# Two graph convolutions, then masked graph attention with residual layer norms

A Trainium2 kernel in raw Bass, and a series of changes to it. Each change is traced through the code, then its result is given.

The kernel splits most fp32 matmul operands into a high and a low F32R part and builds most products from three matmuls, first in two `convolution` layers and then in `attention`. Most engines walk the same software pipeline of static steps around a `Fori` loop, and SBUF and PSUM slots are reused by index modulo two, four, eight or sixteen. In `attention` a chunk t (256 in all, eight per row tile) goes from PE scores to VectorE's masked `tensor_tensor_reduce`, ScalarE's `Exp`, the GpSimd multiply by the adjacency, and PE's transposes and accumulation. Each row tile ends with a division, a residual add and a layer norm on VectorE, its rstd from GpSimd, and SP stores it. Within each function, order between engines comes from explicit semaphores, most of them counted per step, chunk or row tile.

## The inputs

The reference program's inputs, by name, type and shape:

~~~text
x: float32 [4096, 256]
adj: float32 [4096, 4096]
L0_gnn_W1: float32 [512, 256]
L0_gnn_W2: float32 [512, 256]
L1_gnn_W: float32 [256, 256]
L1_gnn_U: float32 [256, 256]
~~~

## The kernel

This version passes the check below.

~~~python
from contextlib import ExitStack
import concourse.bass as bass
from concourse import mybir
F32 = mybir.dt.float32
F32R = mybir.dt.float32r
BF16 = mybir.dt.bfloat16
ALU = mybir.AluOpType
ACT = mybir.ActivationFunctionType
AX = mybir.AxisListType
ds = bass.ds
P = 128
N = 4096
D = 256
FT = D // P
ROWS = 512
NB = N // ROWS
NT = N // P
TPB = ROWS // P
STEPS = 16
RAW = 4
CH = 512
NC = N // CH
HI, LO = 0, 1
EPS = 1e-5
BIG = 1e30
def is_static(v):
    return isinstance(v, int)
def convolution(nc, layer, keep, adjT, src_dram, x_rows, hT_dram, x1_dram):
    first = layer == 1
    node = keep["X"] if first else keep["H"]
    made = keep["H"] if first else keep["X"]
    W, WA, ident = keep["W"][layer], keep["WA"], keep["ident"]
    with ExitStack() as ctx:
        def sb(name, shape, dt):
            return ctx.enter_context(nc.sbuf_tensor(f"{name}{layer}", shape, dt))
        def ps(name):
            return ctx.enter_context(nc.psum_tensor(f"{name}{layer}", [P, 512], F32))
        def sem(name):
            return ctx.enter_context(nc.semaphore(f"{name}{layer}"))
        raw = sb("adj_raw", [P, RAW, 2 * ROWS], F32)
        adj = sb("adj_parts", [P, 2, 2, 2, ROWS], F32R)
        agg = sb("agg_parts", [P, FT, 2, ROWS], F32R)
        src = sb("src_parts", [P, FT, 2, ROWS], F32R)
        src_raw = sb("src_raw", [P, FT, ROWS], F32)
        outT = sb("outT", [P, FT, ROWS], F32)
        aggP = [ps("aggP0"), ps("aggP1")]
        projP = [ps("projP0"), ps("projP1")]
        turnP = [ps("turnP0"), ps("turnP1")]
        raw_in = [sem(f"raw_in{i}_") for i in range(RAW)]
        adj_hi, adj_lo, adj_used = sem("adj_hi"), sem("adj_lo"), sem("adj_used")
        agg0_done, agg_hi, agg_lo = sem("agg0_done"), sem("agg_hi"), sem("agg_lo")
        src_in, src_hi, src_lo = sem("src_in"), sem("src_hi"), sem("src_lo")
        proj_done, turn_done = sem("proj_done"), sem("turn_done")
        outT_ready, outT_out = sem("outT_ready"), sem("outT_out")
        made_hi, made_lo = sem("made_hi"), sem("made_lo")
        if not first:
            xn = sb("x_rows", [P, 2, D], F32)
            y = sb("y", [P, 2, D], F32)
            x1 = sb("x1", [P, 2, D], F32)
            stats, mv = sb("stats", [P, 2, 6], F32), sb("mv", [P, 2, 2], F32)
            veps, rstd = sb("veps", [P, 2, 1], F32), sb("rstd", [P, 2, 1], F32)
            tick = sb("tick", [P, 1], F32)
            x_in = [sem("x_in0_"), sem("x_in1_")]
            x1_out = [sem("x1_out0_"), sem("x1_out1_")]
            y_ready, stats_ready, mv_ready = sem("y_ready"), sem("stats_ready"), sem("mv_ready")
            veps_ready, rstd_ready, x1_ready = sem("veps_ready"), sem("rstd_ready"), sem("x1_ready")
            x1T_hi, x1T_lo, att_done = sem("x1T_hi"), sem("x1T_lo"), sem("att_done")
        LAG = 1 if first else 2
        def walk(eng, step):
            for b in range(2):
                for j in range(STEPS):
                    step(b, j)
            with eng.Fori(2, NB) as b:
                for j in range(STEPS):
                    step(b, j)
            for b in range(NB, NB + LAG):
                for j in range(STEPS):
                    step(b, j)
        def live(b):
            return not is_static(b) or 0 <= b < NB
        block = ctx.enter_context(nc.Block())
        @block.sync
        def _(sp):
            def step(b, j):
                e = b - 1
                if live(b):
                    g = STEPS * b + j
                    if not is_static(b) or g >= RAW:
                        sp.wait_ge(adj_lo, g - RAW + 1)
                    sp.dma_start(raw[:, j % RAW, :], adjT[ds(g, 1), :, :].rearrange("o p n -> (o p) n"))\
                        .then_inc(raw_in[j % RAW], 16)
                if not live(e):
                    return
                if j == 0:
                    if not is_static(e) or e >= 1:
                        sp.wait_ge(src_lo, e)
                    sp.dma_start(src_raw[:, :, :].rearrange("p f n -> p (f n)"),
                                 src_dram[ds(e, 1), :, :].rearrange("o p n -> (o p) n")).then_inc(src_in, 16)
                if not first and j in (1, 3, 5, 7):
                    k = j // 2
                    n = TPB * e + k
                    if not is_static(e) or n >= 2:
                        sp.wait_ge(y_ready, n - 1)
                    sp.dma_start(xn[:, k % 2, :], x_rows[ds(n, 1), :, :].rearrange("o p n -> (o p) n"))\
                        .then_inc(x_in[k % 2], 16)
            walk(sp, step)
        @block.gpsimd
        def _(pool):
            if first:
                return
            with pool.Fori(0, NB) as e:
                for k in range(TPB):
                    n = TPB * e + k
                    pool.wait_ge(veps_ready, n + 1)
                    nc.gpsimd.tensor_tensor(rstd[:, k % 2, :], veps[:, k % 2, :], keep["neg_half"][:, :],
                                            ALU.pow).then_inc(rstd_ready, 1)
        @block.scalar
        def _(act):
            def step(b, j):
                e = b - 1
                if live(b):
                    g = STEPS * b + j
                    act.wait_ge(raw_in[j % RAW], 16 * (STEPS // RAW * b + j // RAW + 1))
                    if not is_static(b) or g >= 2:
                        act.wait_ge(adj_used, g - 1)
                    nc.scalar.activation(adj[:, j % 2, HI, :, :],
                                         raw[:, j % RAW, :].rearrange("p (t n) -> p t n", t=2),
                                         ACT.Copy).then_inc(adj_hi, 1)
                if not first and j == 2 and live(b - 2):
                    w = b - 2
                    for r in range(2):
                        act.wait_ge(att_done, 2 * w + r + 1)
                        nc.scalar.activation(made[:, ds(TPB * w + 2 * r, 2), HI, :],
                                             projP[r][:, :].rearrange("p (t n) -> p t n", t=2),
                                             ACT.Copy).then_inc(made_hi, 1)
                if not live(e):
                    return
                if j == 0:
                    for f in range(FT):
                        if f == 0:
                            act.wait_ge(agg0_done, e + 1)
                        else:
                            act.wait_ge(adj_used, STEPS * (e + 1))
                        if not is_static(e) or e >= 1:
                            act.wait_ge(proj_done, (2 if first else TPB) * e)
                        nc.scalar.activation(agg[:, f, HI, :], aggP[f][:, :], ACT.Copy).then_inc(agg_hi, 1)
                if j == 3:
                    act.wait_ge(src_in, 16 * (e + 1))
                    if not first and (not is_static(e) or e >= 1):
                        act.wait_ge(att_done, 2 * e)
                    nc.scalar.activation(src[:, :, HI, :], src_raw[:, :, :], ACT.Copy).then_inc(src_hi, 1)
                if first:
                    if j in (8, 9):
                        f = j - 8
                        act.wait_ge(proj_done, 2 * e + f + 1)
                        if not is_static(e) or e >= 1:
                            act.wait_ge(turn_done, 2 * e)
                            act.wait_ge(outT_out, 16 * e)
                        nc.scalar.activation(outT[:, f, :], projP[f][:, :], ACT.Relu).then_inc(outT_ready, 1)
                    if j == 10:
                        act.wait_ge(outT_ready, 2 * e + 2)
                        act.dma_start(hT_dram[ds(e, 1), :, :].rearrange("o p n -> (o p) n"),
                                      outT[:, :, :].rearrange("p f n -> p (f n)")).then_inc(outT_out, 16)
                    if j == 12:
                        for r in range(2):
                            act.wait_ge(turn_done, 2 * e + r + 1)
                            nc.scalar.activation(made[:, ds(TPB * e + 2 * r, 2), HI, :],
                                                 turnP[r][:, :].rearrange("p (t n) -> p t n", t=2),
                                                 ACT.Copy).then_inc(made_hi, 1)
                else:
                    if j in (7, 9, 11, 13):
                        k = (j - 7) // 2
                        n = TPB * e + k
                        act.wait_ge(x1_ready, n + 1)
                        act.dma_start(x1_dram[ds(n, 1), :, :].rearrange("o p n -> (o p) n"), x1[:, k % 2, :])\
                            .then_inc(x1_out[k % 2], 16)
                    if j == 14:
                        act.wait_ge(turn_done, TPB * e + TPB)
                        if not is_static(e) or e >= 1:
                            act.wait_ge(outT_out, 16 * e)
                            act.wait_ge(x1T_lo, e)
                        for f in range(FT):
                            nc.scalar.activation(outT[:, f, :], turnP[f][:, :], ACT.Copy).then_inc(outT_ready, 1)
                        act.wait_ge(outT_ready, 2 * e + 2)
                        act.wait_ge(proj_done, TPB * e + TPB)
                        nc.scalar.activation(src[:, :, HI, :], outT[:, :, :], ACT.Copy).then_inc(x1T_hi, 1)
                        act.dma_start(hT_dram[ds(e, 1), :, :].rearrange("o p n -> (o p) n"),
                                      outT[:, :, :].rearrange("p f n -> p (f n)")).then_inc(outT_out, 16)
            walk(act, step)
            act.wait_ge(outT_out, 16 * NB)
            if not first:
                for s in range(2):
                    act.wait_ge(x1_out[s], 16 * NT // 2)
        @block.vector
        def _(dve):
            def low(out, value, high):
                return nc.vector.tensor_tensor(out, value, high, ALU.subtract)
            def step(b, j):
                e = b - 1
                if live(b):
                    g = STEPS * b + j
                    dve.wait_ge(adj_hi, g + 1)
                    low(adj[:, j % 2, LO, :, :], raw[:, j % RAW, :].rearrange("p (t n) -> p t n", t=2),
                        adj[:, j % 2, HI, :, :].bitcast(F32)).then_inc(adj_lo, 1)
                if not first and j == 2 and live(b - 2):
                    w = b - 2
                    for r in range(2):
                        dve.wait_ge(made_hi, 2 * w + r + 1)
                        low(made[:, ds(TPB * w + 2 * r, 2), LO, :],
                            projP[r][:, :].rearrange("p (t n) -> p t n", t=2),
                            made[:, ds(TPB * w + 2 * r, 2), HI, :].bitcast(F32)).then_inc(made_lo, 1)
                if not live(e):
                    return
                if j == 0:
                    for f in range(FT):
                        dve.wait_ge(agg_hi, 2 * e + f + 1)
                        low(agg[:, f, LO, :], aggP[f][:, :], agg[:, f, HI, :].bitcast(F32)).then_inc(agg_lo, 1)
                if j == 3:
                    dve.wait_ge(src_hi, e + 1)
                    low(src[:, :, LO, :], src_raw[:, :, :], src[:, :, HI, :].bitcast(F32)).then_inc(src_lo, 1)
                if first:
                    if j == 12:
                        for r in range(2):
                            dve.wait_ge(made_hi, 2 * e + r + 1)
                            low(made[:, ds(TPB * e + 2 * r, 2), LO, :],
                                turnP[r][:, :].rearrange("p (t n) -> p t n", t=2),
                                made[:, ds(TPB * e + 2 * r, 2), HI, :].bitcast(F32)).then_inc(made_lo, 1)
                    return
                if j in (5, 7, 9, 11):
                    k = (j - 5) // 2
                    n, s = TPB * e + k, k % 2
                    dve.wait_ge(proj_done, n + 1)
                    dve.wait_ge(x_in[s], 16 * (TPB // 2 * e + k // 2 + 1))
                    nc.vector.scalar_tensor_tensor(out=y[:, s, :], in0=projP[s][:, 0:D], scalar=0.0,
                                                   in1=xn[:, s, :], op0=ALU.max, op1=ALU.add).then_inc(y_ready, 1)
                    dve.wait_ge(y_ready, n + 1)
                    nc.vector.bn_stats(stats[:, s, :], y[:, s, :]).then_inc(stats_ready, 1)
                    dve.wait_ge(stats_ready, n + 1)
                    nc.vector.memset(tick[:, :], 0.0)
                    nc.vector.bn_aggr(mv[:, s, :], stats[:, s, :]).then_inc(mv_ready, 1)
                    dve.wait_ge(mv_ready, n + 1)
                    nc.vector.tensor_scalar_add(veps[:, s, :], mv[:, s, 1:2], EPS).then_inc(veps_ready, 1)
                if j in (6, 8, 10, 12):
                    k = (j - 6) // 2
                    n, s = TPB * e + k, k % 2
                    dve.wait_ge(rstd_ready, n + 1)
                    if not is_static(e) or n >= 2:
                        dve.wait_ge(x1_out[s], 16 * (TPB // 2 * e + k // 2))
                        dve.wait_ge(turn_done, n - 1)
                    nc.vector.tensor_scalar(x1[:, s, :], y[:, s, :], mv[:, s, 0:1], rstd[:, s, :],
                                            ALU.subtract, ALU.mult).then_inc(x1_ready, 1)
                if j == 15:
                    dve.wait_ge(x1T_hi, e + 1)
                    low(src[:, :, LO, :], outT[:, :, :], src[:, :, HI, :].bitcast(F32)).then_inc(x1T_lo, 1)
            walk(dve, step)
        @block.tensor
        def _(pe):
            def three(out, stat, mov, start, stop):
                nc.tensor.matmul(out, stat(HI), mov(HI), start=start, stop=False)
                nc.tensor.matmul(out, stat(HI), mov(LO), start=False, stop=False)
                return nc.tensor.matmul(out, stat(LO), mov(HI), start=False, stop=stop)
            def step(b, j):
                e = b - 1
                if live(b):
                    g = STEPS * b + j
                    pe.wait_ge(adj_lo, g + 1)
                    for f in range(FT):
                        if j == 0 and (not is_static(b) or b >= 1):
                            pe.wait_ge(agg_lo, 2 * e + f + 1)
                        for t in range(2):
                            last = three(aggP[f][:, :],
                                         lambda h: node[:, 2 * j + t, h, f * P:(f + 1) * P],
                                         lambda h: adj[:, j % 2, h, t, :],
                                         j == 0 and t == 0, j == STEPS - 1 and t == 1)
                        if f == 1:
                            last.then_inc(adj_used, 1)
                        elif j == STEPS - 1:
                            last.then_inc(agg0_done, 1)
                if not live(e):
                    return
                if first:
                    if j in (5, 6):
                        o = j - 5
                        pe.wait_ge(agg_lo, 2 * e + 2)
                        pe.wait_ge(src_lo, e + 1)
                        if not is_static(e) or e >= 1:
                            pe.wait_ge(outT_ready, 2 * e - 1 + o)
                        for kt in range(2 * FT):
                            part = src if kt < FT else agg
                            last = three(projP[o][:, :], lambda h: W[:, kt, h, o * P:(o + 1) * P],
                                         lambda h: part[:, kt % FT, h, :], kt == 0, kt == 2 * FT - 1)
                        last.then_inc(proj_done, 1)
                    if j == 10:
                        for r in range(2):
                            pe.wait_ge(outT_ready, 2 * e + 2)
                            if not is_static(e) or e >= 1:
                                pe.wait_ge(made_lo, 2 * e - 1 + r)
                            for q in range(2):
                                for f in range(FT):
                                    i = 2 * r + q
                                    last = nc.tensor.transpose(turnP[r][:, q * D + f * P:q * D + (f + 1) * P],
                                                               outT[:, f, i * P:(i + 1) * P], ident[:, :])
                            last.then_inc(turn_done, 1)
                    return
                if j in (3, 5, 7, 9):
                    k = (j - 3) // 2
                    n = TPB * e + k
                    if k == 0:
                        pe.wait_ge(agg_lo, 2 * e + 2)
                        pe.wait_ge(src_lo, e + 1)
                    if k >= 2:
                        pe.wait_ge(y_ready, n - 1)
                    elif not is_static(e) or e >= 1:
                        pe.wait_ge(made_lo, 2 * e - 1 + k)
                    for kt in range(2 * FT):
                        part = src if kt < FT else agg
                        last = three(projP[k % 2][:, 0:D], lambda h: part[:, kt % FT, h, k * P:(k + 1) * P],
                                     lambda h: W[:, kt, h, :], kt == 0, kt == 2 * FT - 1)
                    last.then_inc(proj_done, 1)
                if j in (6, 8, 10, 12):
                    k = (j - 6) // 2
                    n = TPB * e + k
                    pe.wait_ge(x1_ready, n + 1)
                    if k == 0 and (not is_static(e) or e >= 1):
                        pe.wait_ge(outT_ready, 2 * e)
                    for f in range(FT):
                        last = nc.tensor.transpose(turnP[f][:, k * P:(k + 1) * P],
                                                   x1[:, k % 2, f * P:(f + 1) * P], ident[:, :])
                    last.then_inc(turn_done, 1)
                if j == 15:
                    pe.wait_ge(x1T_lo, e + 1)
                    pe.wait_ge(y_ready, TPB * e + TPB)
                    for r in range(2):
                        for q in range(2):
                            i = 2 * r + q
                            for f in range(FT):
                                last = three(projP[r][:, q * D:(q + 1) * D],
                                             lambda h: src[:, f, h, i * P:(i + 1) * P],
                                             lambda h: WA[:, f, h, :], f == 0, f == FT - 1)
                        last.then_inc(att_done, 1)
            walk(pe, step)
def setup(nc, keep, x_nodes, w1, w2, wa, waT, uT, m_dram):
    with ExitStack() as ctx:
        def sb(name, shape, dt):
            return ctx.enter_context(nc.sbuf_tensor(name, shape, dt))
        def sem(name):
            return ctx.enter_context(nc.semaphore(name))
        XS = 4
        NX = NT // XS
        w_raw = sb("w_raw", [P, 5, FT, D], F32)
        t_raw = sb("t_raw", [P, 2, FT, D], F32)
        z = sb("z", [P, FT, D], F32)
        m = sb("m", [P, FT, D], F32)
        x_raw = sb("x_raw", [P, NX, XS, D], F32)
        zP = ctx.enter_context(nc.psum_tensor("zP", [P, FT, D], F32))
        mP = ctx.enter_context(nc.psum_tensor("mP", [P, FT, D], F32))
        w_in, t_in = sem("w_in"), sem("t_in")
        x_in = [sem(f"x_chunk{i}") for i in range(NX)]
        w_hi, x_hi, z_done, z_ready, m_done, m_ready, m_out = (
            sem(n) for n in ("w_hi", "x_hi", "z_done", "z_ready", "m_done", "m_ready", "m_out"))
        zeroed, done = sem("zeroed"), sem("setup_done")
        W1, W2, WA, X = keep["W"][1], keep["W"][2], keep["WA"], keep["X"]
        block = ctx.enter_context(nc.Block())
        @block.sync
        def _(sp):
            for i in range(NX):
                sp.dma_start(x_raw[:, i, :, :], x_nodes[:, i * XS:(i + 1) * XS, :]).then_inc(x_in[i], 16)
        @block.gpsimd
        def _(pool):
            nc.gpsimd.memset(keep["ident"][:, :], 0.0).then_inc(zeroed, 1)
            nc.gpsimd.memset(keep["neg_half"][:, :], -0.5).then_inc(done, 1)
            pool.wait_ge(zeroed, 1)
            nc.gpsimd.affine_select(out=keep["ident"][:, :], in_=keep["ident"][:, :], compare_op=ALU.not_equal,
                                    fill=1.0, base=0, pattern=[[-1, P]], channel_multiplier=1).then_inc(done, 1)
        @block.scalar
        def _(act):
            act.dma_start(t_raw[:, 0, :, :], waT).then_inc(t_in, 16)
            act.dma_start(t_raw[:, 1, :, :], uT).then_inc(t_in, 16)
            act.dma_start(w_raw[:, 0:2, :, :].rearrange("p a f n -> p (a f) n"), w1).then_inc(w_in, 16)
            act.dma_start(w_raw[:, 2:4, :, :].rearrange("p a f n -> p (a f) n"), w2).then_inc(w_in, 16)
            act.dma_start(w_raw[:, 4, :, :], wa).then_inc(w_in, 16)
            act.wait_ge(w_in, 48)
            nc.scalar.activation(W1[:, :, HI, :], w_raw[:, 0:2, :, :].rearrange("p a f n -> p (a f) n"),
                                 ACT.Copy).then_inc(w_hi, 1)
            nc.scalar.activation(W2[:, :, HI, :], w_raw[:, 2:4, :, :].rearrange("p a f n -> p (a f) n"),
                                 ACT.Copy).then_inc(w_hi, 1)
            nc.scalar.activation(WA[:, :, HI, :], w_raw[:, 4, :, :], ACT.Copy).then_inc(w_hi, 1)
            for i in range(NX):
                act.wait_ge(x_in[i], 16)
                nc.scalar.activation(X[:, i * XS:(i + 1) * XS, HI, :], x_raw[:, i, :, :],
                                     ACT.Copy).then_inc(x_hi, 1)
            act.wait_ge(m_done, 1)
            nc.scalar.activation(m[:, :, :], mP[:, :, :], ACT.Copy).then_inc(m_ready, 1)
            act.wait_ge(m_ready, 1)
            act.dma_start(m_dram, m[:, :, :]).then_inc(m_out, 16)
            act.wait_ge(m_out, 16)
        @block.vector
        def _(dve):
            sub = ALU.subtract
            dve.wait_ge(z_done, 1)
            nc.vector.tensor_copy(z[:, :, :], zP[:, :, :]).then_inc(z_ready, 1)
            dve.wait_ge(w_hi, 3)
            for out, value in ((W1, w_raw[:, 0:2, :, :].rearrange("p a f n -> p (a f) n")),
                               (W2, w_raw[:, 2:4, :, :].rearrange("p a f n -> p (a f) n")),
                               (WA, w_raw[:, 4, :, :])):
                nc.vector.tensor_tensor(out[:, :, LO, :], value, out[:, :, HI, :].bitcast(F32), sub)\
                    .then_inc(done, 1)
            for i in range(NX):
                dve.wait_ge(x_hi, i + 1)
                at = slice(i * XS, (i + 1) * XS)
                nc.vector.tensor_tensor(X[:, at, LO, :], x_raw[:, i, :, :], X[:, at, HI, :].bitcast(F32), sub)\
                    .then_inc(done, 1)
        @block.tensor
        def _(pe):
            pe.wait_ge(t_in, 32)
            for o in range(FT):
                for k in range(FT):
                    last = nc.tensor.matmul(zP[:, o, :], t_raw[:, 1, k, o * P:(o + 1) * P], t_raw[:, 0, k, :],
                                            start=k == 0, stop=k == FT - 1)
            last.then_inc(z_done, 1)
            pe.wait_ge(z_ready, 1)
            for o in range(FT):
                for k in range(FT):
                    last = nc.tensor.matmul(mP[:, o, :], t_raw[:, 0, k, o * P:(o + 1) * P], z[:, k, :],
                                            start=k == 0, stop=k == FT - 1)
            last.then_inc(m_done, 1)
def attention(nc, keep, adj_dram, x1T_dram, x1_dram, m_dram, out):
    H, XT = keep["X"], keep["H"].rearrange("p t h n -> p (t h n)").rearrange("p (f h n) -> p f h n", f=FT, h=2)
    ident = keep["ident"]
    SLOTS = 16
    BODY = 16
    LAST = NT * NC
    with ExitStack() as ctx:
        def sb(name, shape, dt):
            return ctx.enter_context(nc.sbuf_tensor(name, shape, dt))
        def ps(name, shape=(P, 512)):
            return ctx.enter_context(nc.psum_tensor(name, list(shape), F32))
        def sem(name):
            return ctx.enter_context(nc.semaphore(name))
        adj = sb("adj", [P, SLOTS, CH], F32)
        pm = sb("pm", [P, NC, CH], F32)
        bias = sb("bias", [P, 2, CH], BF16)
        turned = sb("turned", [P, 2, 2, CH], F32R)
        M = sb("score_m", [P, FT, 2, D], F32R)
        strip = sb("strip", [P, (2 * NC - 1) * P], BF16)
        q = sb("q", [P, FT, 2, 2 * P], F32R)
        mx, sums = sb("mx", [P, 2, NC], F32), sb("sums", [P, 2, NC], F32)
        mrow, nmax = sb("mrow", [P, 2, 1], F32), sb("nmax", [P, 2, 1], F32)
        rsum, rinv = sb("rsum", [P, 2, 1], F32), sb("rinv", [P, 2, 1], F32)
        tick = sb("tick_att", [P, 1], F32)
        cross = sb("cross", [P, D], F32)
        both = sb("both", [P, D], F32)
        x1 = sb("x1_rows", [P, 2, D], F32)
        y = sb("y_att", [P, D], F32)
        fin = sb("fin", [P, 2, D], F32)
        stats, mv = sb("stats_att", [P, 2, 6], F32), sb("mv_att", [P, 2, 2], F32)
        veps, rstd = sb("veps_att", [P, 2, 1], F32), sb("rstd_att", [P, 2, 1], F32)
        scoreP = [ps(f"scoreP{i}") for i in range(4)]
        turnP = [ps("turn_att0"), ps("turn_att1")]
        accP = ps("accP")
        qP = ps("qP", (P, FT, 2 * P))
        adj_in = [sem(f"adj_in{i}") for i in range(SLOTS // 2)]
        xt_in = [sem(f"xt_in{i}") for i in range(4)]
        x1_in = [sem("x1_in0"), sem("x1_in1")]
        out_sent = [sem("out_sent0"), sem("out_sent1")]
        xt_hi, xt_lo = sem("xt_hi"), sem("xt_lo")
        m_in, m_hi, m_lo, zeroed, strip_ready = (sem(n) for n in ("m_in", "m_hi", "m_lo", "zeroed_strip", "strip_ready"))
        m_raw = pm[:, 0, :].rearrange("p (f n) -> p f n", f=FT)
        q_done, q_hi, q_lo = sem("q_done"), sem("q_hi"), sem("q_lo")
        diag_added, bias_ready = sem("diag_added"), sem("bias_ready")
        scores_done, masked, mrow_ready, nmax_ready = (sem(n) for n in
                                                       ("scores_done", "masked", "mrow_ready", "nmax_ready"))
        exp_done, weighted, turn_done = sem("exp_done"), sem("weighted"), sem("turn_att_done")
        turned_hi, turned_lo, av_done = sem("turned_hi"), sem("turned_lo"), sem("av_done")
        cross_ready, acc_read, rsum_ready, rinv_ready = (sem(n) for n in
                                                         ("cross_ready", "acc_read", "rsum_ready", "rinv_ready"))
        y_ready, stats_ready, mv_ready = sem("y_att_ready"), sem("stats_att_ready"), sem("mv_att_ready")
        veps_ready, rstd_ready, fin_ready = sem("veps_att_ready"), sem("rstd_att_ready"), sem("fin_ready")
        def walk(eng, step, tail=BODY + 1):
            for s in range(BODY):
                step(0, s)
            with eng.Fori(1, NT // 2 - 1) as k:
                for s in range(BODY):
                    step(k, s)
            for s in range(BODY + tail):
                step(NT // 2 - 1 + s // BODY, s % BODY)
        def live(k, s, back):
            return not is_static(k) or 0 <= BODY * k + s - back < LAST
        block = ctx.enter_context(nc.Block())
        @block.sync
        def _(sp):
            def adj_load(k, s8):
                w = SLOTS // 2 * k + s8
                sp.dma_start(adj[:, 2 * s8:2 * s8 + 2, :].rearrange("p c n -> p (c n)"),
                             adj_dram[ds(w, 1), :, :].rearrange("o p n -> (o p) n")).then_inc(adj_in[s8], 16)
            def x1_load(n, s):
                sp.dma_start(x1[:, s, :], x1_dram[ds(n, 1), :, :].rearrange("o p n -> (o p) n"))\
                    .then_inc(x1_in[s], 16)
            def stage(c):
                r = c % 4
                sp.dma_start(adj[:, 8 + 2 * r:10 + 2 * r, :], x1T_dram[c, :, :]
                             .rearrange("p (f n) -> p f n", f=FT)).then_inc(xt_in[r], 16)
            sp.dma_start(m_raw, m_dram).then_inc(m_in, 16)
            stage(0)
            stage(1)
            for s8 in range(4):
                adj_load(0, s8)
                if s8 < 2:
                    stage(2 + s8)
            for c in range(4, NC):
                sp.wait_ge(xt_lo, c - 3)
                stage(c)
            for n in range(2):
                x1_load(n, n)
            for s8 in range(4, 8):
                sp.wait_ge(xt_lo, s8 + 1)
                adj_load(0, s8)
            def store(n, s):
                sp.wait_ge(fin_ready, n + 1)
                sp.dma_start(out[ds(n, 1), :, :].rearrange("o p n -> (o p) n"), fin[:, s, :])\
                    .then_inc(out_sent[s], 16)
            with sp.Fori(1, NT // 2) as k:
                for s8 in range(8):
                    sp.wait_ge(weighted, 16 * k + 2 * s8 - 14)
                    adj_load(k, s8)
                    if s8 == 7:
                        for u in range(2):
                            store(2 * k - 2 + u, u)
                            sp.wait_ge(y_ready, 2 * k - 1 + u)
                            x1_load(2 * k + u, u)
            for n in (NT - 2, NT - 1):
                store(n, n % 2)
            for s in range(2):
                sp.wait_ge(out_sent[s], 16 * NT // 2)
        @block.gpsimd
        def _(pool):
            def diag(k, s, ahead):
                p, s = k + (s + ahead) // BODY, (s + ahead) % BODY
                u, c = s // NC, s % NC
                pool.wait_ge(adj_in[s // 2], 16 * (p + 1))
                col = s * CH + (p % 2) * (2 * P) + u * P
                off = (NC - 1 - c) * P + (p // 2) * P
                at = adj[:, :, :].rearrange("p c n -> p (c n)")[:, ds(col, P)]
                nc.gpsimd.tensor_tensor(at, at, strip[:, ds(off, P)], ALU.add).then_inc(diag_added, 1)
            def step(k, s):
                if live(k, s, 7):
                    t = BODY * k + s - 7
                    a = (s - 7) % BODY
                    pool.wait_ge(exp_done, t + 1)
                    nc.gpsimd.tensor_tensor(pm[:, a % NC, :], pm[:, a % NC, :], adj[:, a, :], ALU.mult)\
                        .then_inc(weighted, 1)
                if live(k, s, -4):
                    diag(k, s, 4)
                if s % NC == 3 and (not is_static(k) or 0 <= 2 * k + s // NC - 2 < NT):
                    n = 2 * k + s // NC - 2
                    r = s // NC
                    pool.wait_ge(veps_ready, n + 1)
                    nc.gpsimd.tensor_tensor(rstd[:, r, :], veps[:, r, :], keep["neg_half"][:, :], ALU.pow)\
                        .then_inc(rstd_ready, 1)
            nc.gpsimd.memset(strip[:, :], 0.0).then_inc(zeroed, 1)
            pool.wait_ge(zeroed, 1)
            mid = strip[:, (NC - 1) * P:NC * P]
            nc.gpsimd.affine_select(out=mid, in_=mid, compare_op=ALU.not_equal, fill=1.0, base=0,
                                    pattern=[[-1, P]], channel_multiplier=1).then_inc(strip_ready, 1)
            pool.wait_ge(strip_ready, 1)
            for s in range(4):
                diag(0, s, 0)
            walk(pool, step)
        @block.scalar
        def _(act):
            def xt_high(c):
                act.wait_ge(xt_in[c % 4], 16 * (c // 4 + 1))
                nc.scalar.activation(XT[:, :, HI, c * CH:(c + 1) * CH],
                                     adj[:, 8 + 2 * (c % 4):10 + 2 * (c % 4), :], ACT.Copy).then_inc(xt_hi, 1)
            def q_high(pair):
                act.wait_ge(q_done, pair + 1)
                nc.scalar.activation(q[:, :, HI, :], qP[:, :, :], ACT.Copy).then_inc(q_hi, 1)
            def step(k, s):
                if is_static(k) and k == 0 and s + 2 < NC:
                    xt_high(s + 2)
                if s == 15 and (not is_static(k) or k + 1 < NT // 2):
                    act.wait_ge(scores_done, BODY * k + BODY)
                    q_high(k + 1)
                if live(k, s, 7):
                    t, a = BODY * k + s - 7, (s - 7) % BODY
                    u, c = a // NC, a % NC
                    if c == 0:
                        m = 2 * k + (s - 7) // NC
                        act.wait_ge(nmax_ready, m + 1)
                    nc.scalar.activation(pm[:, c, :], pm[:, c, :], ACT.Exp, bias=nmax[:, u, :],
                                         accum_out=sums[:, u, c:c + 1]).then_inc(exp_done, 1)
                if live(k, s, 8):
                    t, c = BODY * k + s - 8, s % NC
                    act.wait_ge(turn_done, t + 1)
                    if not is_static(k) or t >= 2:
                        act.wait_ge(av_done, t - 1)
                    nc.scalar.activation(turned[:, c % 2, HI, :], turnP[c % 2][:, :], ACT.Copy)\
                        .then_inc(turned_hi, 1)
                if s % NC == 1 and (not is_static(k) or 0 <= 2 * k + s // NC - 2 < NT):
                    n = 2 * k + s // NC - 2
                    act.wait_ge(av_done, NC * n + NC)
                    if not is_static(k) or n >= 1:
                        act.wait_ge(acc_read, n)
                    nc.scalar.activation(cross[:, :], accP[:, D:2 * D], ACT.Copy).then_inc(cross_ready, 1)
            act.wait_ge(m_in, 16)
            nc.scalar.activation(M[:, :, HI, :], m_raw, ACT.Copy).then_inc(m_hi, 1)
            xt_high(0)
            q_high(0)
            xt_high(1)
            walk(act, step)
        @block.vector
        def _(dve):
            def low(out, value, high):
                return nc.vector.tensor_tensor(out, value, high, ALU.subtract)
            def xt_low(c):
                dve.wait_ge(xt_hi, c + 1)
                low(XT[:, :, LO, c * CH:(c + 1) * CH], adj[:, 8 + 2 * (c % 4):10 + 2 * (c % 4), :],
                    XT[:, :, HI, c * CH:(c + 1) * CH].bitcast(F32)).then_inc(xt_lo, 1)
            def q_low(pair):
                dve.wait_ge(q_hi, pair + 1)
                low(q[:, :, LO, :], qP[:, :, :], q[:, :, HI, :].bitcast(F32)).then_inc(q_lo, 1)
            def mask_bias(k, s, ahead):
                t, a = BODY * k + s + ahead, (s + ahead) % BODY
                if not is_static(k) or t >= 2:
                    dve.wait_ge(masked, t - 1)
                dve.wait_ge(diag_added, t + 1)
                nc.vector.tensor_scalar(bias[:, a % 2, :], adj[:, a, :], 0.0, -BIG, ALU.is_le, ALU.mult)\
                    .then_inc(bias_ready, 1)
            def step(k, s):
                if is_static(k) and k == 0 and s + 2 < NC:
                    xt_low(s + 2)
                if live(k, s, -1):
                    mask_bias(k, s, 1)
                if live(k, s, 0):
                    t, u, c = BODY * k + s, s // NC, s % NC
                    dve.wait_ge(scores_done, t + 1)
                    dve.wait_ge(bias_ready, t + 1)
                    if is_static(k) and t == 0:
                        dve.wait_ge(m_lo, 1)
                    if not is_static(k) or t >= NC:
                        dve.wait_ge(turn_done, t - NC + 1)
                    if not is_static(k) or t >= 1:
                        dve.wait_ge(masked, t)
                    nc.vector.memset(tick[:, :], 0.0)
                    nc.vector.tensor_tensor_reduce(out=pm[:, c, :], in0=scoreP[s % 4][:, :], in1=bias[:, s % 2, :],
                                                   scale=1.0, scalar=-2.0 * BIG, op0=ALU.add, op1=ALU.max,
                                                   accum_out=mx[:, u, c:c + 1]).then_inc(masked, 1)
                    if c == NC - 1:
                        m = 2 * k + u
                        dve.wait_ge(masked, t + 1)
                        nc.vector.reduce_max(mrow[:, u, :], mx[:, u, :], AX.X).then_inc(mrow_ready, 1)
                        dve.wait_ge(mrow_ready, m + 1)
                        nc.vector.tensor_scalar_mul(nmax[:, u, :], mrow[:, u, :], -1.0).then_inc(nmax_ready, 1)
                if s == 15 and (not is_static(k) or k + 1 < NT // 2):
                    q_low(k + 1)
                if live(k, s, 8):
                    t, c = BODY * k + s - 8, s % NC
                    dve.wait_ge(turned_hi, t + 1)
                    low(turned[:, c % 2, LO, :], turnP[c % 2][:, :], turned[:, c % 2, HI, :].bitcast(F32))\
                        .then_inc(turned_lo, 1)
                if s % NC == 1 and (not is_static(k) or 0 <= 2 * k + s // NC - 2 < NT):
                    n, r = 2 * k + s // NC - 2, s // NC
                    dve.wait_ge(cross_ready, n + 1)
                    nc.vector.tensor_tensor(both[:, :], accP[:, 0:D], cross[:, :], ALU.add).then_inc(acc_read, 1)
                    nc.vector.reduce_sum(rsum[:, r, :], sums[:, r, :], AX.X).then_inc(rsum_ready, 1)
                    dve.wait_ge(rsum_ready, n + 1)
                    nc.vector.reciprocal(rinv[:, r, :], rsum[:, r, :]).then_inc(rinv_ready, 1)
                    dve.wait_ge(rinv_ready, n + 1)
                    dve.wait_ge(acc_read, n + 1)
                    dve.wait_ge(x1_in[r], 16 * k)
                    nc.vector.scalar_tensor_tensor(out=y[:, :], in0=both[:, :], scalar=rinv[:, r, :],
                                                   in1=x1[:, r, :], op0=ALU.mult, op1=ALU.add).then_inc(y_ready, 1)
                    dve.wait_ge(y_ready, n + 1)
                    nc.vector.bn_stats(stats[:, r, :], y[:, :]).then_inc(stats_ready, 1)
                    dve.wait_ge(stats_ready, n + 1)
                    nc.vector.memset(tick[:, :], 0.0)
                    nc.vector.bn_aggr(mv[:, r, :], stats[:, r, :]).then_inc(mv_ready, 1)
                    dve.wait_ge(mv_ready, n + 1)
                    nc.vector.tensor_scalar_add(veps[:, r, :], mv[:, r, 1:2], EPS).then_inc(veps_ready, 1)
                if s % NC == 5 and (not is_static(k) or 0 <= 2 * k + s // NC - 2 < NT):
                    n, r = 2 * k + s // NC - 2, s // NC
                    dve.wait_ge(rstd_ready, n + 1)
                    if not is_static(k) or n >= 2:
                        dve.wait_ge(out_sent[r], 16 * (k - 1))
                    nc.vector.tensor_scalar(fin[:, r, :], y[:, :], mv[:, r, 0:1], rstd[:, r, :],
                                            ALU.subtract, ALU.mult).then_inc(fin_ready, 1)
            dve.wait_ge(m_hi, 1)
            low(M[:, :, LO, :], m_raw, M[:, :, HI, :].bitcast(F32)).then_inc(m_lo, 1)
            xt_low(0)
            q_low(0)
            xt_low(1)
            mask_bias(0, 0, 0)
            walk(dve, step)
        @block.tensor
        def _(pe):
            def three(out, stat, mov, start, stop):
                nc.tensor.matmul(out, stat(HI), mov(HI), start=start, stop=False)
                nc.tensor.matmul(out, stat(HI), mov(LO), start=False, stop=False)
                return nc.tensor.matmul(out, stat(LO), mov(HI), start=False, stop=stop)
            def q_pair(pair):
                for o in range(FT):
                    for f in range(FT):
                        last = three(qP[:, o, :], lambda h: M[:, f, h, o * P:(o + 1) * P],
                                     lambda h: XT[:, f, h, ds(2 * P * pair, 2 * P)], f == 0, f == FT - 1)
                last.then_inc(q_done, 1)
            def step(k, s):
                if live(k, s, 0):
                    t, u, c = BODY * k + s, s // NC, s % NC
                    if s == 0:
                        pe.wait_ge(q_lo, k + 1)
                    if is_static(k) and k == 0 and s < NC:
                        pe.wait_ge(xt_lo, s + 1)
                    if not is_static(k) or t >= 4:
                        pe.wait_ge(masked, t - 3)
                    for f in range(FT):
                        last = three(scoreP[s % 4][:, :], lambda h: q[:, f, h, u * P:(u + 1) * P],
                                     lambda h: XT[:, f, h, c * CH:(c + 1) * CH], f == 0, f == FT - 1)
                    last.then_inc(scores_done, 1)
                if s == 13 and (not is_static(k) or k + 1 < NT // 2):
                    pe.wait_ge(q_lo, k + 1)
                    q_pair(k + 1)
                if live(k, s, 8):
                    t, c = BODY * k + s - 8, s % NC
                    pe.wait_ge(weighted, t + 1)
                    if not is_static(k) or t >= 2:
                        pe.wait_ge(turned_lo, t - 1)
                    for i in range(CH // P):
                        last = nc.tensor.transpose(turnP[c % 2][:, i * P:(i + 1) * P],
                                                   pm[:, c, i * P:(i + 1) * P], ident[:, :])
                    last.then_inc(turn_done, 1)
                if live(k, s, 9):
                    t, c = BODY * k + s - 9, (s - 9) % NC
                    pe.wait_ge(turned_lo, t + 1)
                    if c == 0:
                        m = 2 * k + (s - 9) // NC
                        if not is_static(k) or m >= 1:
                            pe.wait_ge(acc_read, m)
                    for i in range(CH // P):
                        j = c * (CH // P) + i
                        at = slice(i * P, (i + 1) * P)
                        nc.tensor.matmul(accP[:, :], turned[:, c % 2, HI, at],
                                         H[:, j, :, :].rearrange("p h n -> p (h n)"),
                                         start=j == 0, stop=False)
                        last = nc.tensor.matmul(accP[:, 0:D], turned[:, c % 2, LO, at], H[:, j, HI, :],
                                                start=False, stop=j == NT - 1)
                    last.then_inc(av_done, 1)
            pe.wait_ge(m_lo, 1)
            pe.wait_ge(xt_lo, 1)
            q_pair(0)
            walk(pe, step)
def build(nc, x_nodes, x_rows, xT, adjT, adjN, w1, w2, wa, waT, uT, out):
    h1T = nc.dram_tensor("h1T", (NB, P, FT * ROWS), F32, kind="Internal").ap()
    x1T = nc.dram_tensor("x1T", (NB, P, FT * ROWS), F32, kind="Internal").ap()
    x1 = nc.dram_tensor("x1d", (NT, P, D), F32, kind="Internal").ap()
    m = nc.dram_tensor("md", (P, FT, D), F32, kind="Internal").ap()
    with ExitStack() as ctx:
        def sb(where, name, shape, dt):
            return where.enter_context(nc.sbuf_tensor(name, shape, dt))
        keep = {
            "X": sb(ctx, "node_x", [P, NT, 2, D], F32R),
            "H": sb(ctx, "node_h", [P, NT, 2, D], F32R),
            "ident": sb(ctx, "ident", [P, P], F32),
            "neg_half": sb(ctx, "neg_half", [P, 1], F32),
        }
        with ExitStack() as both:
            keep["WA"] = sb(both, "wa_parts", [P, FT, 2, D], F32R)
            keep["W"] = {2: sb(both, "w2_parts", [P, 2 * FT, 2, D], F32R)}
            with ExitStack() as one:
                keep["W"][1] = sb(one, "w1_parts", [P, 2 * FT, 2, D], F32R)
                setup(nc, keep, x_nodes, w1, w2, wa, waT, uT, m)
                convolution(nc, 1, keep, adjT, xT, None, h1T, None)
            convolution(nc, 2, keep, adjT, h1T, x_rows, x1T, x1)
        attention(nc, keep, adjN, x1T, x1, m, out)
def kernel(x, adj, L0_gnn_W1, L0_gnn_W2, L1_gnn_W, L1_gnn_U):
    import numpy as np
    import concourse.bacc as bacc
    from concourse.bass_utils import run_bass_kernel_spmd
    x, adj = np.asarray(x), np.asarray(adj)
    tiles = lambda w: np.ascontiguousarray(np.asarray(w).reshape(-1, P, D).transpose(1, 0, 2))
    arrays = {
        "x_nodes": tiles(x),
        "x_rows": x.reshape(NT, P, D),
        "xT": np.ascontiguousarray(x.reshape(NB, ROWS, FT, P).transpose(0, 3, 2, 1)).reshape(NB, P, FT * ROWS),
        "adjT": np.ascontiguousarray(adj.reshape(NB, ROWS, STEPS, 2, P).transpose(0, 2, 4, 3, 1))
        .reshape(NB * STEPS, P, 2 * ROWS),
        "adjN": np.ascontiguousarray(adj.reshape(NT, P, NC // 2, 2 * CH).transpose(0, 2, 1, 3))
        .reshape(NT * NC // 2, P, 2 * CH),
        "w1": tiles(L0_gnn_W1),
        "w2": tiles(L0_gnn_W2),
        "wa": tiles(L1_gnn_W),
        "waT": tiles(np.asarray(L1_gnn_W).T),
        "uT": tiles(np.asarray(L1_gnn_U).T),
    }
    nc = bacc.Bacc("TRN2", target_bir_lowering=False, num_devices=1)
    args = [nc.dram_tensor(n, a.shape, mybir.dt.from_np(a.dtype), kind="ExternalInput").ap()
            for n, a in arrays.items()]
    out = nc.dram_tensor("out", (NT, P, D), F32, kind="ExternalOutput").ap()
    build(nc, *args, out)
    r = run_bass_kernel_spmd(nc, [arrays], core_ids=[0])
    return r.results[0]["out"].reshape(N, D)
~~~

## The check

Each version is built for the chip and then run in the instruction-level simulator with its race detector on. The run must end, and the outputs must be finite and agree with the reference within bounds. A version can fail by a data race (a PSUM bank conflict among them), a semaphore race, a deadlock, NaN or inf, wrong values, a read of memory that it has not written, or a refusal by the build. The simulator fills memory that was never written with NaN and refuses most reads of bytes that still belong to an earlier tile.

## Change 1, to the kernel above

~~~diff
--- before.py
+++ after.py
@@ -639,9 +639,7 @@
                         dve.wait_ge(m_lo, 1)
                     if not is_static(k) or t >= NC:
                         dve.wait_ge(turn_done, t - NC + 1)
-                    if not is_static(k) or t >= 1:
-                        dve.wait_ge(masked, t)
-                    nc.vector.memset(tick[:, :], 0.0)
+                    dve.wait_ge(bias_ready, 1)
                     nc.vector.tensor_tensor_reduce(out=pm[:, c, :], in0=scoreP[s % 4][:, :], in1=bias[:, s % 2, :],
                                                    scale=1.0, scalar=-2.0 * BIG, op0=ALU.add, op1=ALU.max,
                                                    accum_out=mx[:, u, c:c + 1]).then_inc(masked, 1)
~~~

The change drops the wait on masked and the memset of tick ahead of tensor_tensor_reduce and puts a wait for bias_ready to reach 1 there. Two things are to be checked: whether tensor_tensor_reduce is still ordered against earlier VectorE accesses of pm, mx and bias for every t, and whether the instruction is accepted by the build with the waits that now stand directly before it.

At chunk t `tensor_tensor_reduce` writes `pm[:, c, :]` and `mx[:, u, c:c + 1]` and reads `bias[:, s % 2, :]`. VectorE last wrote that pm block at t - 8, and from t = 8 `dve.wait_ge(turn_done, t - NC + 1)` waits for that chunk's transpose, which stands behind `weighted`, `exp_done` and `nmax_ready`, the last raised after VectorE's own wait on `masked`. At t = 0 `m_lo` covers the read of `m_raw` in block 0. The mx element was written at t - 16 and read by `reduce_max`, whose `mrow_ready` VectorE awaited. The bias slot is covered by `dve.wait_ge(bias_ready, t + 1)`. All three are ordered for t = 0 to 255.

The new wait asks `bias_ready` for 1, a constant the line with t + 1 has already passed, so it cannot block. It adds one more wait to a stack, the form that stands before `scalar_tensor_tensor`, and the reduce keeps its operands and `.then_inc(masked, 1)`. The memset of tick that stays, before `bn_aggr`, is closed for each n by `dve.wait_ge(mv_ready, n + 1)`.

Verdict: it passes the check.

Result: the version passed the check.

## Change 2, on top of change 1

~~~diff
--- before.py
+++ after.py
@@ -639,7 +639,7 @@
                         dve.wait_ge(m_lo, 1)
                     if not is_static(k) or t >= NC:
                         dve.wait_ge(turn_done, t - NC + 1)
-                    dve.wait_ge(bias_ready, 1)
+                    nc.vector.memset(tick[:, :], 0.0)
                     nc.vector.tensor_tensor_reduce(out=pm[:, c, :], in0=scoreP[s % 4][:, :], in1=bias[:, s % 2, :],
                                                    scale=1.0, scalar=-2.0 * BIG, op0=ALU.add, op1=ALU.max,
                                                    accum_out=mx[:, u, c:c + 1]).then_inc(masked, 1)
~~~

The change replaces the wait for bias_ready to reach 1 ahead of tensor_tensor_reduce with a memset of tick, without a wait on masked beside it. Two things are to be checked: whether every memset of tick is ordered behind the previous write of tick for all t up to LAST - 1, and whether tensor_tensor_reduce is ordered against earlier accesses of pm, mx and bias.

The memset of tick carries no increment, so its end shows through the increments behind it on VectorE's queue, first the reduce's `masked`. In step t the call `mask_bias(k, s, 1)` waits `masked` for t before the memset, so for t = 1 to 254 the memset of t - 1 has ended. That call runs under `live(k, s, -1)`, which needs t + 1 < `LAST` = 256, so step 255 lacks it. The newest masked wait is then 254, from step 254, and proves chunk 253.

Step 255 still waits `scores_done` for 256, `bias_ready` for 256 and `turn_done` for 248. PE's scores of 255 needed `masked` 252; the 256th `bias_ready` comes from a mask_bias queued ahead of step 254's memset; `turn_done` 248 reaches back to chunk 247 and, through PE's wait for `turned_lo` 246, to VectorE's step 253. The memset of 255 is therefore unordered against the memset of 254, a race on tick. Both write 0.0, so a chip would hold the same bytes; the detector's rule is what breaks.

The reduce itself holds: `turn_done` 248 covers pm block 7, `mrow_ready` 30 covers mx, and `bias_ready` covers bias.

Verdict: it fails with a data race.

Result: the version failed with a data race.

~~~text
RaceCondition: Single-core race (core 0)
WRITE(tick_att) without proper synchronization with prior op WRITE(tick_att) which is DVE instruction #2170, but this WRITE is only synchronized with DVE instructions through #2169.
Prior Instruction I-5252 : DVE Memset wait:S[turn_att_done]>=247 out=[dt.float32@tick_att_set:[[1, 128], [1, 1]]] mode=Const constant=0 
Current Instruction I-5259 : DVE Memset wait:S[turn_att_done]>=248 out=[dt.float32@tick_att_set:[[1, 128], [1, 1]]] mode=Const constant=0 
~~~

## Change 3, to the kernel above

~~~diff
--- before.py
+++ after.py
@@ -519,17 +519,24 @@
                 sp.wait_ge(fin_ready, n + 1)
                 sp.dma_start(out[ds(n, 1), :, :].rearrange("o p n -> (o p) n"), fin[:, s, :])\
                     .then_inc(out_sent[s], 16)
-            with sp.Fori(1, NT // 2) as k:
+            def turnover(n, u):
+                store(n, u)
+                sp.wait_ge(y_ready, n + 1)
+                x1_load(n + 2, u)
+            def pair(k):
                 for s8 in range(8):
                     sp.wait_ge(weighted, 16 * k + 2 * s8 - 14)
                     adj_load(k, s8)
+                    if s8 == 3 and (not is_static(k) or k >= 2):
+                        turnover(2 * k - 3, 1)
                     if s8 == 7:
-                        for u in range(2):
-                            store(2 * k - 2 + u, u)
-                            sp.wait_ge(y_ready, 2 * k - 1 + u)
-                            x1_load(2 * k + u, u)
-            for n in (NT - 2, NT - 1):
-                store(n, n % 2)
+                        turnover(2 * k - 2, 0)
+            pair(1)
+            with sp.Fori(2, NT // 2) as k:
+                pair(k)
+            turnover(NT - 3, 1)
+            store(NT - 2, 0)
+            store(NT - 1, 1)
             for s in range(2):
                 sp.wait_ge(out_sent[s], 16 * NT // 2)
         @block.gpsimd
~~~

The change moves each odd row tile's store and x1 reload from the end of one pair to the middle of the next, peeling the first pair and adding a tail. Two things are to be checked: whether SP's waits on fin_ready and y_ready before the later adj_load calls form no cycle, and whether the counts of x1_in and out_sent match the VectorE waits for every n.

At `s8 == 3` of pair k, SP waits for row tile 2k - 3, whose fin VectorE makes at chunk step 16k - 3. That step needs the mask of chunk 16k - 2, and its rstd comes from GpSimd behind the diag of chunk 16k - 1; `adj_load(k - 1, 7)` already brought both. At `s8 == 7` tile 2k - 2 is made at step 16k + 5, which needs adjacency chunks up to 16k + 7, while SP has issued up to 16k + 15. The x1 rows of both tiles were issued in pair k - 1 or at the start. So SP never waits ahead of a load its producer needs, and no cycle forms.

Slot 0 loads tiles 0, 2 to 30; slot 1 loads 1, then 3 to 29 in pairs 2 to 15, then 31 in the tail: sixteen each. Tile n = 2k + r - 2 is load k of slot r, as `16 * k` asks. Each reload waits `y_ready` n + 1. Stores are 0 to 28 and 30, and 1 to 27, 29 and 31, sixteen each, so `16 * (k - 1)` and the final 256 are met.

Verdict: it passes the check.

Result: the version passed the check.

## Change 4, on top of change 1

This one passes the check and is taken as given; some later changes start from it.

~~~diff
--- before.py
+++ after.py
@@ -59,7 +59,6 @@
             x1 = sb("x1", [P, 2, D], F32)
             stats, mv = sb("stats", [P, 2, 6], F32), sb("mv", [P, 2, 2], F32)
             veps, rstd = sb("veps", [P, 2, 1], F32), sb("rstd", [P, 2, 1], F32)
-            tick = sb("tick", [P, 1], F32)
             x_in = [sem("x_in0_"), sem("x_in1_")]
             x1_out = [sem("x1_out0_"), sem("x1_out1_")]
             y_ready, stats_ready, mv_ready = sem("y_ready"), sem("stats_ready"), sem("mv_ready")
@@ -236,7 +235,7 @@
                     dve.wait_ge(y_ready, n + 1)
                     nc.vector.bn_stats(stats[:, s, :], y[:, s, :]).then_inc(stats_ready, 1)
                     dve.wait_ge(stats_ready, n + 1)
-                    nc.vector.memset(tick[:, :], 0.0)
+                    dve.wait_ge(stats_ready, 1)
                     nc.vector.bn_aggr(mv[:, s, :], stats[:, s, :]).then_inc(mv_ready, 1)
                     dve.wait_ge(mv_ready, n + 1)
                     nc.vector.tensor_scalar_add(veps[:, s, :], mv[:, s, 1:2], EPS).then_inc(veps_ready, 1)
@@ -447,7 +446,6 @@
         mx, sums = sb("mx", [P, 2, NC], F32), sb("sums", [P, 2, NC], F32)
         mrow, nmax = sb("mrow", [P, 2, 1], F32), sb("nmax", [P, 2, 1], F32)
         rsum, rinv = sb("rsum", [P, 2, 1], F32), sb("rinv", [P, 2, 1], F32)
-        tick = sb("tick_att", [P, 1], F32)
         cross = sb("cross", [P, D], F32)
         both = sb("both", [P, D], F32)
         x1 = sb("x1_rows", [P, 2, D], F32)
@@ -671,7 +669,7 @@
                     dve.wait_ge(y_ready, n + 1)
                     nc.vector.bn_stats(stats[:, r, :], y[:, :]).then_inc(stats_ready, 1)
                     dve.wait_ge(stats_ready, n + 1)
-                    nc.vector.memset(tick[:, :], 0.0)
+                    dve.wait_ge(stats_ready, 1)
                     nc.vector.bn_aggr(mv[:, r, :], stats[:, r, :]).then_inc(mv_ready, 1)
                     dve.wait_ge(mv_ready, n + 1)
                     nc.vector.tensor_scalar_add(veps[:, r, :], mv[:, r, 1:2], EPS).then_inc(veps_ready, 1)
~~~

## Change 5, on top of change 4

~~~diff
--- before.py
+++ after.py
@@ -192,6 +192,8 @@
                     act.wait_ge(x1_out[s], 16 * NT // 2)
         @block.vector
         def _(dve):
+            held = dve.alloc_register(f"held{layer}")
+            dve.reg_mov(held, 0)
             def low(out, value, high):
                 return nc.vector.tensor_tensor(out, value, high, ALU.subtract)
             def step(b, j):
@@ -235,7 +237,7 @@
                     dve.wait_ge(y_ready, n + 1)
                     nc.vector.bn_stats(stats[:, s, :], y[:, s, :]).then_inc(stats_ready, 1)
                     dve.wait_ge(stats_ready, n + 1)
-                    dve.wait_ge(stats_ready, 1)
+                    dve.reg_add(held, held, 1)
                     nc.vector.bn_aggr(mv[:, s, :], stats[:, s, :]).then_inc(mv_ready, 1)
                     dve.wait_ge(mv_ready, n + 1)
                     nc.vector.tensor_scalar_add(veps[:, s, :], mv[:, s, 1:2], EPS).then_inc(veps_ready, 1)
@@ -608,6 +610,8 @@
             walk(act, step)
         @block.vector
         def _(dve):
+            held = dve.alloc_register("held")
+            dve.reg_mov(held, 0)
             def low(out, value, high):
                 return nc.vector.tensor_tensor(out, value, high, ALU.subtract)
             def xt_low(c):
@@ -619,8 +623,6 @@
                 low(q[:, :, LO, :], qP[:, :, :], q[:, :, HI, :].bitcast(F32)).then_inc(q_lo, 1)
             def mask_bias(k, s, ahead):
                 t, a = BODY * k + s + ahead, (s + ahead) % BODY
-                if not is_static(k) or t >= 2:
-                    dve.wait_ge(masked, t - 1)
                 dve.wait_ge(diag_added, t + 1)
                 nc.vector.tensor_scalar(bias[:, a % 2, :], adj[:, a, :], 0.0, -BIG, ALU.is_le, ALU.mult)\
                     .then_inc(bias_ready, 1)
@@ -637,7 +639,7 @@
                         dve.wait_ge(m_lo, 1)
                     if not is_static(k) or t >= NC:
                         dve.wait_ge(turn_done, t - NC + 1)
-                    dve.wait_ge(bias_ready, 1)
+                    dve.reg_add(held, held, 1)
                     nc.vector.tensor_tensor_reduce(out=pm[:, c, :], in0=scoreP[s % 4][:, :], in1=bias[:, s % 2, :],
                                                    scale=1.0, scalar=-2.0 * BIG, op0=ALU.add, op1=ALU.max,
                                                    accum_out=mx[:, u, c:c + 1]).then_inc(masked, 1)
@@ -669,7 +671,7 @@
                     dve.wait_ge(y_ready, n + 1)
                     nc.vector.bn_stats(stats[:, r, :], y[:, :]).then_inc(stats_ready, 1)
                     dve.wait_ge(stats_ready, n + 1)
-                    dve.wait_ge(stats_ready, 1)
+                    dve.reg_add(held, held, 1)
                     nc.vector.bn_aggr(mv[:, r, :], stats[:, r, :]).then_inc(mv_ready, 1)
                     dve.wait_ge(mv_ready, n + 1)
                     nc.vector.tensor_scalar_add(veps[:, r, :], mv[:, r, 1:2], EPS).then_inc(veps_ready, 1)
~~~

The change replaces the constant waits before bn_aggr and tensor_tensor_reduce with a reg_add on a new register, held, and drops mask_bias's wait on masked. Two things are to be checked: whether mask_bias overwrites a bias slot only after the tensor_tensor_reduce that reads it has finished, and whether reg_add leaves bn_aggr and tensor_tensor_reduce in a form the build accepts with their waits kept.

`bias` has two slots, so mask_bias of chunk 2 writes slot 0, which `tensor_tensor_reduce` of chunk 0 reads. VectorE's queue runs as follows: in step 0 mask_bias of chunk 1, then the reduce of chunk 0; in step 1 `xt_low(3)`, then mask_bias of chunk 2. Between that reduce and that write VectorE waits `xt_hi` for 4 and `diag_added` for 3. ScalarE raises the first behind `xt_in[3]`, GpSimd the second behind `adj_in[1]`; SP issues both loads without a wait. Neither count carries the end of the reduce. Its signal is `masked`, which VectorE first awaits in the `c == NC - 1` branch, at t = 7.

Queue position does not fill the gap: the Trainium skill's VectorE page calls the spacing between two operations a start-to-start gap and not a data fence. The write of bias slot 0 races with the read.

The reg_adds step `held` on VectorE's own sequencer. The waits on `stats_ready` n + 1 and `bias_ready` t + 1 stay ahead of `bn_aggr` and the reduce, so that place holds.

Verdict: it fails with a data race.

Result: the version failed with a data race.

~~~text
RaceCondition: Single-core race (core 0)
WRITE(bias) without proper synchronization with prior op READ(bias) which is DVE instruction #524, but this WRITE is only synchronized with DVE instructions through #521.
Prior Instruction I-4638 : DVE TENSOR_TENSOR_REDUCE_ADD_MAX wait:S[m_lo]>=1 out=[dt.float32@pm_set:[[4096, 128], [1, 512]], dt.float32@mx_set:[[16, 128], [1, 1]]] in=[dt.float32@scoreP0_set:[[512, 128], [1, 512]], dt.bfloat16@bias_set:[[1024, 128], [1, 512]], -2000000000000000000000000000000, 1] isa_opcode=174 verify=True op_name=TENSOR_TENSOR_REDUCE_ADD_MAX rd1_en=True subdim=0 shape=CustomDveShape.TTSS imm2=0.0 row=1 perf_max=0 stateful=False 
[cut]
~~~

## Change 6, on top of change 1

This one passes the check and is taken as given; some later changes start from it.

~~~diff
--- before.py
+++ after.py
@@ -236,7 +236,7 @@
                     dve.wait_ge(y_ready, n + 1)
                     nc.vector.bn_stats(stats[:, s, :], y[:, s, :]).then_inc(stats_ready, 1)
                     dve.wait_ge(stats_ready, n + 1)
-                    nc.vector.memset(tick[:, :], 0.0)
+                    dve.wait_ge(proj_done, 1)
                     nc.vector.bn_aggr(mv[:, s, :], stats[:, s, :]).then_inc(mv_ready, 1)
                     dve.wait_ge(mv_ready, n + 1)
                     nc.vector.tensor_scalar_add(veps[:, s, :], mv[:, s, 1:2], EPS).then_inc(veps_ready, 1)
@@ -639,7 +639,7 @@
                         dve.wait_ge(m_lo, 1)
                     if not is_static(k) or t >= NC:
                         dve.wait_ge(turn_done, t - NC + 1)
-                    dve.wait_ge(bias_ready, 1)
+                    dve.wait_ge(scores_done, 1)
                     nc.vector.tensor_tensor_reduce(out=pm[:, c, :], in0=scoreP[s % 4][:, :], in1=bias[:, s % 2, :],
                                                    scale=1.0, scalar=-2.0 * BIG, op0=ALU.add, op1=ALU.max,
                                                    accum_out=mx[:, u, c:c + 1]).then_inc(masked, 1)
~~~

## Change 7, on top of change 6

~~~diff
--- before.py
+++ after.py
@@ -59,7 +59,6 @@
             x1 = sb("x1", [P, 2, D], F32)
             stats, mv = sb("stats", [P, 2, 6], F32), sb("mv", [P, 2, 2], F32)
             veps, rstd = sb("veps", [P, 2, 1], F32), sb("rstd", [P, 2, 1], F32)
-            tick = sb("tick", [P, 1], F32)
             x_in = [sem("x_in0_"), sem("x_in1_")]
             x1_out = [sem("x1_out0_"), sem("x1_out1_")]
             y_ready, stats_ready, mv_ready = sem("y_ready"), sem("stats_ready"), sem("mv_ready")
@@ -447,7 +446,6 @@
         mx, sums = sb("mx", [P, 2, NC], F32), sb("sums", [P, 2, NC], F32)
         mrow, nmax = sb("mrow", [P, 2, 1], F32), sb("nmax", [P, 2, 1], F32)
         rsum, rinv = sb("rsum", [P, 2, 1], F32), sb("rinv", [P, 2, 1], F32)
-        tick = sb("tick_att", [P, 1], F32)
         cross = sb("cross", [P, D], F32)
         both = sb("both", [P, D], F32)
         x1 = sb("x1_rows", [P, 2, D], F32)
@@ -621,8 +619,6 @@
                 low(q[:, :, LO, :], qP[:, :, :], q[:, :, HI, :].bitcast(F32)).then_inc(q_lo, 1)
             def mask_bias(k, s, ahead):
                 t, a = BODY * k + s + ahead, (s + ahead) % BODY
-                if not is_static(k) or t >= 2:
-                    dve.wait_ge(masked, t - 1)
                 dve.wait_ge(diag_added, t + 1)
                 nc.vector.tensor_scalar(bias[:, a % 2, :], adj[:, a, :], 0.0, -BIG, ALU.is_le, ALU.mult)\
                     .then_inc(bias_ready, 1)
@@ -671,7 +667,7 @@
                     dve.wait_ge(y_ready, n + 1)
                     nc.vector.bn_stats(stats[:, r, :], y[:, :]).then_inc(stats_ready, 1)
                     dve.wait_ge(stats_ready, n + 1)
-                    nc.vector.memset(tick[:, :], 0.0)
+                    dve.wait_ge(cross_ready, 1)
                     nc.vector.bn_aggr(mv[:, r, :], stats[:, r, :]).then_inc(mv_ready, 1)
                     dve.wait_ge(mv_ready, n + 1)
                     nc.vector.tensor_scalar_add(veps[:, r, :], mv[:, r, 1:2], EPS).then_inc(veps_ready, 1)
~~~

The change removes both tick buffers, puts a wait for cross_ready to reach 1 before attention's bn_aggr, and drops mask_bias's wait on masked. Two things are to be checked: whether bn_aggr in attention still reads stats only after bn_stats has completed and builds behind that wait, and whether each write of a bias slot is ordered after the tensor_tensor_reduce that read it.

In attention's row-tile block VectorE waits `cross_ready` for n + 1 before it adds `accP`, so the later wait for 1 passes at once. `dve.wait_ge(stats_ready, n + 1)` still stands ahead of `bn_aggr`, one increment per `bn_stats`, so the statistics are complete. The memset it replaces was tick's remaining use, so the declarations can go. This place holds.

The bias buffer has two slots, and chunk t uses slot t % 2. In step 0 VectorE queues the reduce of chunk 0, which reads slot 0. In step 1, after `xt_low(3)`, it queues mask_bias of chunk 2, which writes slot 0. The waits between them are `xt_hi` for 4, raised by ScalarE after SP's `stage(3)`, and `diag_added` for 3, raised by GpSimd after SP's `adj_load(0, 1)`. SP issues both without waiting on VectorE. The reduce reports its end through `masked`, and VectorE first waits on that in the `c == NC - 1` branch at t = 7. So the write of slot 0 for chunk 2 is unordered against the read for chunk 0: a data race on bias.

Verdict: it fails with a data race.

Result: the version failed with a data race.

~~~text
RaceCondition: Single-core race (core 0)
WRITE(bias) without proper synchronization with prior op READ(bias) which is DVE instruction #524, but this WRITE is only synchronized with DVE instructions through #521.
Prior Instruction I-4635 : DVE TENSOR_TENSOR_REDUCE_ADD_MAX wait:S[scores_done]>=1 out=[dt.float32@pm_set:[[4096, 128], [1, 512]], dt.float32@mx_set:[[16, 128], [1, 1]]] in=[dt.float32@scoreP0_set:[[512, 128], [1, 512]], dt.bfloat16@bias_set:[[1024, 128], [1, 512]], -2000000000000000000000000000000, 1] isa_opcode=174 verify=True op_name=TENSOR_TENSOR_REDUCE_ADD_MAX rd1_en=True subdim=0 shape=CustomDveShape.TTSS imm2=0.0 row=1 perf_max=0 stateful=False 
[cut]
~~~

## Change 8, on top of change 6

~~~diff
--- before.py
+++ after.py
@@ -236,7 +236,7 @@
                     dve.wait_ge(y_ready, n + 1)
                     nc.vector.bn_stats(stats[:, s, :], y[:, s, :]).then_inc(stats_ready, 1)
                     dve.wait_ge(stats_ready, n + 1)
-                    dve.wait_ge(proj_done, 1)
+                    nc.vector.memset(tick[:, :], 0.0)
                     nc.vector.bn_aggr(mv[:, s, :], stats[:, s, :]).then_inc(mv_ready, 1)
                     dve.wait_ge(mv_ready, n + 1)
                     nc.vector.tensor_scalar_add(veps[:, s, :], mv[:, s, 1:2], EPS).then_inc(veps_ready, 1)
~~~

The change puts the memset of tick back before convolution's bn_aggr in place of the wait for proj_done to reach 1, leaving attention as it was. Two things are to be checked: whether successive memsets of tick in convolution are ordered one behind another across row tiles, and whether tensor_tensor_reduce in attention is correct and accepted by the build behind its wait on scores_done.

In `convolution` the block for tile n runs `bn_stats`, the wait on `stats_ready` n + 1, the memset of tick, `bn_aggr` with `.then_inc(mv_ready, 1)`, and then `dve.wait_ge(mv_ready, n + 1)`. The memset sits ahead of `bn_aggr` on a queue that the Trainium skill's PSUM page calls strict FIFO, so the increment of `mv_ready` stands behind it. VectorE passes that wait before it reaches tile n + 1, so each of the 32 memsets after the first is ordered behind the one before.

In `attention` the reduce of chunk t waits `scores_done` t + 1, `bias_ready` t + 1 and, from t = 8, `turn_done` t - 7; these cover scoreP, bias and the pm block. The further wait for `scores_done` 1 is a constant already met, one more in that stack, and the reduce keeps its operands and its increment of `masked`. mask_bias waits `masked` t - 1 before it refills the slot read two chunks earlier. Attention's own memset of tick before `bn_aggr` is closed by its `mv_ready` n + 1.

Verdict: it passes the check.

Result: the version passed the check.

## Change 9, on top of change 4

~~~diff
--- before.py
+++ after.py
@@ -59,6 +59,7 @@
             x1 = sb("x1", [P, 2, D], F32)
             stats, mv = sb("stats", [P, 2, 6], F32), sb("mv", [P, 2, 2], F32)
             veps, rstd = sb("veps", [P, 2, 1], F32), sb("rstd", [P, 2, 1], F32)
+            tick = sb("tick", [P, 1], F32)
             x_in = [sem("x_in0_"), sem("x_in1_")]
             x1_out = [sem("x1_out0_"), sem("x1_out1_")]
             y_ready, stats_ready, mv_ready = sem("y_ready"), sem("stats_ready"), sem("mv_ready")
@@ -619,8 +620,6 @@
                 low(q[:, :, LO, :], qP[:, :, :], q[:, :, HI, :].bitcast(F32)).then_inc(q_lo, 1)
             def mask_bias(k, s, ahead):
                 t, a = BODY * k + s + ahead, (s + ahead) % BODY
-                if not is_static(k) or t >= 2:
-                    dve.wait_ge(masked, t - 1)
                 dve.wait_ge(diag_added, t + 1)
                 nc.vector.tensor_scalar(bias[:, a % 2, :], adj[:, a, :], 0.0, -BIG, ALU.is_le, ALU.mult)\
                     .then_inc(bias_ready, 1)
~~~

The change declares tick again in convolution, without a use, and drops the wait on masked from mask_bias. Two things are to be checked: whether every buffer in convolution still fits and keeps its contents with tick allocated, and whether mask_bias writes bias[:, a % 2, :] only after the tensor_tensor_reduce two chunks earlier has finished reading that slot.

`tick` is [P, 1] in F32, 4 bytes per partition. With it, the buffers live in layer 2 come to 207,448 bytes per partition by their printed shapes: 131,588 for node_x, node_h, ident and neg_half, 12,288 for the weights, and 63,572 in `convolution`. The Trainium skill's SBUF page gives about 208 KiB usable, 212,992 bytes. Everything fits, and tick is a buffer of its own, so the others keep their contents.

mask_bias of chunk t writes `bias[:, a % 2, :]`, the slot that the reduce of chunk t - 2 reads. VectorE queues the reduce of chunk 0 on slot 0 in step 0, then in step 1 `xt_low(3)` and mask_bias of chunk 2 on slot 0. The waits between are `xt_hi` 4 and `diag_added` 3, which follow SP's `stage(3)` and `adj_load(0, 1)`, both issued without a wait. Neither depends on the reduce, whose end raises `masked`; VectorE first awaits that at t = 7. The write of bias slot 0 therefore races with the read two chunks earlier.

Verdict: it fails with a data race.

Result: the version failed with a data race.

~~~text
RaceCondition: Single-core race (core 0)
WRITE(bias) without proper synchronization with prior op READ(bias) which is DVE instruction #524, but this WRITE is only synchronized with DVE instructions through #521.
Prior Instruction I-4635 : DVE TENSOR_TENSOR_REDUCE_ADD_MAX wait:S[bias_ready]>=1 out=[dt.float32@pm_set:[[4096, 128], [1, 512]], dt.float32@mx_set:[[16, 128], [1, 1]]] in=[dt.float32@scoreP0_set:[[512, 128], [1, 512]], dt.bfloat16@bias_set:[[1024, 128], [1, 512]], -2000000000000000000000000000000, 1] isa_opcode=174 verify=True op_name=TENSOR_TENSOR_REDUCE_ADD_MAX rd1_en=True subdim=0 shape=CustomDveShape.TTSS imm2=0.0 row=1 perf_max=0 stateful=False 
[cut]
~~~
